# A change to a kernel

A Trainium2 kernel in raw Bass. Each change is traced through the code before it is run; then its result is given, and at the end why.

## The inputs

From the reference program:

~~~python
kernel_name = 'mk_gps_d1_gnn_r8_a14c37'
~~~

The reference program's inputs, by name, type and shape:

~~~text
x: float32 [1250, 768]
src: int32 [40000]
dst: int32 [40000]
L0_gnn_W1: float32 [768, 1024]
L0_gnn_a_src1: float32 [4, 256]
L0_gnn_a_dst1: float32 [4, 256]
L0_gnn_b1: float32 [1024]
L0_gnn_g1: float32 [1024]
L0_gnn_be1: float32 [1024]
L0_gnn_Wr1: float32 [768, 1024]
L0_gnn_br1: float32 [1024]
L0_gnn_W2: float32 [1024, 768]
L0_gnn_a_src2: float32 [1, 768]
L0_gnn_a_dst2: float32 [1, 768]
L0_gnn_b2: float32 [768]
L0_gnn_g2: float32 [768]
L0_gnn_be2: float32 [768]
L0_gnn_Wr2: float32 [1024, 768]
L0_gnn_br2: float32 [768]
L0_mix_W_qkv: float32 [768, 2304]
L0_mix_b_qkv: float32 [2304]
L0_mix_W_out: float32 [768, 768]
L0_mix_b_out: float32 [768]
L0_ffn_gate_w: float32 [768, 4]
L0_ffn_gate_b: float32 [4]
L0_ffn_gate_center: float32 [4]
L0_ffn_w1: float32 [4, 768, 384]
L0_ffn_b1: float32 [4, 384]
L0_ffn_w2: float32 [4, 384, 768]
L0_ffn_b2: float32 [4, 768]
~~~

## The kernel

This version passes the check below. Parts that the changes do not touch are left out, as marked.

~~~python
from contextlib import ExitStack
import concourse.bass as bass
from concourse import mybir
F32 = mybir.dt.float32
BF16 = mybir.dt.bfloat16
U16 = mybir.dt.uint16
I32 = mybir.dt.int32
ALU = mybir.AluOpType
ACT = mybir.ActivationFunctionType
AX_X = mybir.AxisListType.X
NEG = -1.0e30
KB = 256
N, D = 1250, 768
R = 125
T = N // R
KD = D // 128
HEADS, HID = 4, 256
HC = HEADS * HID
KH = HC // 128
EDGES = 40000
# ... lines 21 to 26 stand in the diff
GROUPS = [(0, 4), (4, 3), (7, 3)]
LN_EPS = 1e-5
MIX_EPS = 1e-6
class Shared:
    pass
class Chain:
    def __init__(self, eng, s):
        self.eng, self.sem, self.count = eng, s, 0
    def __call__(self, ins):
        self.count += 1
        ins.then_inc(self.sem, 1)
        self.eng.wait_ge(self.sem, self.count)
def area(m, kb, words, parts=128):
    return m.arena[0:parts, int(kb * KB):int(kb * KB) + words]
# ... lines 41 to 46 left out
def moments(dve, link, stats, t, src, mv, done):
    half = src.shape[1] // 2
    if t >= 2:
        dve.wait_ge(done, t - 1)
    dve.bn_stats(stats[0:R, t % 2, 0:6], src[:, 0:half]).then_inc(link.sem, 1)
# ... lines 52 to 54 left out
def mixer_phase(nc, m, io):
    X = area(m, 0, T * D, R).rearrange("p (t c) -> p t c", t=T)
    QT = area(m, 30, KD * N).rearrange("p (k n) -> p k n", k=KD)
    K = area(m, 60, T * D, R).rearrange("p (t c) -> p t c", t=T)
    V = area(m, 120, T * D, R).rearrange("p (t c) -> p t c", t=T)
    W_SLOT = [area(m, 150 + 9 * i, KD * 384).rearrange("p (k c) -> p k c", k=KD) for i in range(2)]
# ... lines 61 to 67 left out
    XNT, ps = m.XNT, m.ps
    x_in, w_in = m.sems("x_in", T), m.sems("w_qkv_in", 2)
    b_in, const_ok = m.sem("b_in"), m.sem("const_ok")
    mv_ok, sd_ok, xn_ok, xt_ok, xnt_ok, xb_ok = (m.sem(s) for s in ("mv_ok", "sd_ok", "xn_ok", "xt_ok", "xnt_ok", "xb_ok"))
    prod_ok, prod_out, min_ok, exp_ok, phi_ok = (m.sem(s) for s in ("prod_ok", "prod_out", "min_ok", "exp_ok", "phi_ok"))
    kv_ok, kvb_ok, y_ok, yt_ok, o_ok, o_out, res_out = (
        m.sem(s) for s in ("kv_ok", "kvb_ok", "y_ok", "yt_ok", "o_ok", "o_out", "res_out"))
    dve_own = m.sem("dve_own1")
    UNITS = ([("q", s, (i, j)) for s in range(2) for i in range(3) for j in range(3)]
             + [("k", s, t) for s in range(2) for t in range(T)] + [("v", s, t) for s in range(2) for t in range(T)])
# ... lines 78 to 81 left out
        kind, s, at = UNITS[u]
# ... lines 83 to 86 left out
    with nc.Block() as block:
        @block.sync
        def _(sp):
            for t in range(T):
                sp.dma_start(X[:, t, :], tile_rows(io.x, t)).then_inc(x_in[t], 16)
                if t < 2:
                    sp.dma_start(W_SLOT[t], slab_of(io.W_qkv, 384 * t, 384)).then_inc(w_in[t], 16)
            sp.dma_start(BROW, rows_of(io.b_qkv[D:3 * D])).then_inc(b_in, 16)
            sp.dma_start(BO, rows_of(io.b_out)).then_inc(b_in, 16)
            with nc.allow_non_contiguous_dma(reason="768 words, once"):
                sp.dma_start(BQ, io.b_qkv[0:D].rearrange("(k p) -> p k", p=128)).then_inc(b_in, 16)
            for i in range(2, 8):
                sp.wait_ge(prod_ok, units_to[i - 2])
                w = slab_of(io.W_qkv, 384 * i, 384) if i < 6 else slab_of(io.W_out, 384 * (i - 6), 384)
                sp.dma_start(W_SLOT[i % 2], w).then_inc(w_in[i % 2], 16)
            for t in range(T):
                sp.wait_ge(o_out, T + t + 1)
                sp.dma_start(tile_rows(m.res_d, t), X[:, t, :]).then_inc(res_out, 16)
            sp.wait_ge(res_out, 16 * T)
# ... lines 106 to 131 left out
        def _(act):
            def copy_xt(t):
                for j in range(2):
                    act.wait_ge(xt_ok, 2 * t + j + 1)
                    act.copy(XNT[:, 3 * j:3 * j + 3, R * t:R * t + R],
                             ps[:, 2 * (t % 2) + j, 0:3 * R].rearrange("p (k n) -> p k n", k=3)).then_inc(xnt_ok, 1)
            act.wait_ge(const_ok, 3)
            for t in range(T):
                act.wait_ge(mv_ok, t + 1)
                act.activation(m.sd[0:R, t:t + 1], m.mv[0:R, t, 1:2], ACT.Sqrt, bias=m.eps[0:R, :]).then_inc(sd_ok, 1)
                if t >= 1:
                    copy_xt(t - 1)
            copy_xt(T - 1)
            for u in range(NPHI):
                z = unit_out(u)
                act.wait_ge(min_ok, u + 1)
                tm = TM[u % 2][0:z.shape[0], 0:z.shape[1]]
                act.activation(tm, tm, ACT.Exp).then_inc(exp_ok, 1)
# ... lines 150 to 201 left out
        def _(pe):
            pe.wait_ge(const_ok, 7)
            for t in range(T):
                pe.wait_ge(xn_ok, t + 1)
                for j in range(2):
                    if t >= 2:
                        pe.wait_ge(xnt_ok, 2 * (t - 2) + j + 1)
                    for k in range(3):
                        tr = pe.transpose(ps[:, 2 * (t % 2) + j, R * k:R * k + R],
# ... lines 211 to 213 left out
            for u, (kind, s, at) in enumerate(UNITS):
# ... lines 215 to 219 left out
                for k in range(KD):
                    if kind == "q":
                        c, _ = SPANS[at[1]]
# ... lines 223 to 225 left out
                    mm = pe.matmul(ps[0:p, u % 4, 0:w], a, b, start=k == 0, stop=k == KD - 1)
                mm.then_inc(prod_ok, 1)
            pe.wait_ge(prod_out, len(UNITS))
            pe.wait_ge(phi_ok, NPHI)
            for j in range(KD):
# ... lines 231 to 235 left out
                for t in range(T):
                    mm = pe.matmul(ps[:, 4 + j % 2, 128:256], K[:, t, c], m.ones[0:R, :], start=t == 0, stop=t == T - 1)
                mm.then_inc(kv_ok, 1)
            for u in range(3 * KD):
                j, (c, w), b = u // 3, SPANS[u % 3], 2 * (u % 2)
# ... lines 241 to 246 left out
            for u in range(2 * T):
                s, t = divmod(u, T)
                pe.wait_ge(w_in[s], 16 * 4)
                if u >= 4:
                    pe.wait_ge(o_out, u - 3)
                for k in range(KD):
# ... lines 253 to 410 stand in the diff
        self.ngroups = heads * len(GROUPS)
        self.P = [area(m, 50 + 20 * i, T * 500, R).rearrange("p (t n) -> p t n", t=T) for i in range(2)]
        self.WK = [area(m, 171 + 2 * i, 500, R) for i in range(4)]
        self.DG = [area(m, 179 + 2 * i, 500, R) for i in range(2)]
        self.ASB = area(m, 183, N, R)
        self.JUNK = area(m, 188, N // 2, R).bitcast(BF16)
        self.MB = [area(m, 191 + 2 * i, 500, R) for i in range(2)]
        sm = area(m, 190.5, 128, R)
        self.MX, self.Z = sm[:, 0:T], sm[:, T:2 * T]
# ... lines 420 to 422 left out
        sem = {s: m.sem(f"{name}_{s}") for s in ("score_ok", "dg_ok", "spread_ok", "asb_ok", "max_ok", "lre_ok",
                                                 "mb_ok", "sub_ok", "e_ok", "p_ok", "agg_ok", "agg_out")}
        self.score_ok, self.dg_ok, self.spread_ok = sem["score_ok"], sem["dg_ok"], sem["spread_ok"]
        self.asb_ok, self.max_ok, self.mb_ok = sem["asb_ok"], sem["max_ok"], sem["mb_ok"]
        self.lre_ok, self.sub_ok, self.e_ok, self.p_ok = sem["lre_ok"], sem["sub_ok"], sem["e_ok"], sem["p_ok"]
        self.agg_ok, self.agg_out = sem["agg_ok"], sem["agg_out"]
# ... lines 429 to 436 left out
    def columns(self, g):
        t0, n = GROUPS[g % 3]
# ... lines 439 to 441 left out
    def pool_diagonal(self, pool, s):
# ... lines 443 to 447 left out
        else:
            h, t0, n = self.columns(s[1])
# ... lines 450 to 459 left out
    def pool(self, pool):
        for s in self.spreads[0:5]:
            self.pool_diagonal(pool, s)
        for g in range(self.ngroups):
            h, t0, n = self.columns(g)
            pool.wait_ge(self.mb_ok, g + 1)
            for t in range(T):
                at = T * g + t
# ... lines 468 to 475 left out
    def act_scores(self, act, h, j):
        c, w = SPANS[j]
        act.wait_ge(self.spread_ok, self.order[("as", h, j)] + 1)
        if h >= 1:
            act.wait_ge(self.max_ok, h)
        act.copy(self.ASB[:, c:c + w], self.m.ps[0:R, 2 + j % 2, 0:w]).then_inc(self.asb_ok, 1)
    def act(self, act):
        m = self.m
        def lrelu(g, t):
            h, t0, n = self.columns(g)
            at = T * g + t
            if at >= 4:
                act.wait_ge(self.p_ok, at - 3)
            act.activation(self.WK[at % 4][:, 0:R * n], m.ps[0:R, 4 + 2 * (g % 2), 0:R * n], ACT.Relu,
                           bias=m.AS8[:, h, t:t + 1], scale=0.8).then_inc(self.lre_ok, 1)
        for g in range(self.ngroups):
            h, t0, n = self.columns(g)
            act.wait_ge(self.spread_ok, self.order[("m", g)] + 1)
            act.copy(self.MB[g % 2][:, 0:R * n], m.ps[0:R, 5 + 2 * (g % 2), 0:R * n]).then_inc(self.mb_ok, 1)
            lrelu(g, 0)
            lrelu(g, 1)
            for t in range(T):
                at = T * g + t
                if t + 2 < T:
                    lrelu(g, t + 2)
                wk = self.WK[at % 4][:, 0:R * n]
                act.wait_ge(self.sub_ok, at + 1)
                act.activation(wk, wk, ACT.Exp, bias=m.AS2[:, h, t:t + 1]).then_inc(self.e_ok, 1)
                if g % 3 == 1 and h + 1 < self.heads and t in (3, 5, 7):
                    self.act_scores(act, h + 1, (t - 3) // 2)
# ... lines 506 to 513 stand in the diff
        dve.scalar_tensor_tensor(out=self.ADM[h % 2], in0=self.m.AD[:, h, :], scalar=0.2, in1=self.M, op0=ALU.mult,
                                 op1=ALU.subtract).then_inc(self.max_ok, 1)
    def dve(self, dve, link, finish):
        for t in range(T):
            self.dve_max_step(dve, link, 0, t)
        self.dve_maxima(dve, link, 0)
        for g in range(self.ngroups + 1):
# ... lines 521 to 524 left out
            if makes:
                h, t0, n = self.columns(g)
                if g >= 2:
                    dve.wait_ge(self.agg_ok, self.tiles_to(g - 1))
            for t in range(T):
                if makes:
                    at = T * g + t
                    dve.wait_ge(self.e_ok, at + 1)
                    dve.tensor_tensor(self.P[g % 2][:, t, 0:R * n], self.WK[at % 4][:, 0:R * n],
                                      self.m.C[:, t, R * t0:R * (t0 + n)], ALU.mult).then_inc(self.p_ok, 1)
# ... lines 535 to 541 left out
    def pe_spread(self, pe, s):
        m, i = self.m, self.order[s]
        pe.wait_ge(self.dg_ok, i + 1)
        if s[0] == "as":
            w, bank = SPANS[s[2]][1], 2 + s[2] % 2
            copied = 3 * s[1] + (1 if s[2] == 2 else 0)
            if copied:
                pe.wait_ge(self.asb_ok, copied)
        else:
            g = s[1]
            w, bank = R * self.columns(g)[2], 4 + 2 * (g % 2) + (s[0] == "m")
            if g >= 2:
                pe.wait_ge(*((self.mb_ok, g - 1) if s[0] == "m" else (self.lre_ok, T * (g - 1))))
        pe.matmul(m.ps[0:R, bank, 0:w], m.ones[0:R, 0:R], self.DG[i % 2][:, 0:w], start=True, stop=True)\
          .then_inc(self.spread_ok, 1)
    def pe(self, pe):
# ... lines 558 to 560 left out
        for g in range(self.ngroups):
            h, t0, n = self.columns(g)
# ... lines 563 to 565 left out
            for i in range(n):
# ... lines 567 to 569 left out
                for b in range(self.nb):
                    c, w = (0, self.width + 1) if self.nb == 1 else ((0, 384), (384, 385))[b]
                    bank = (tile % 2) * self.nb + b
                    for t in range(T):
                        if i == 0 and b == 0:
                            pe.wait_ge(self.p_ok, T * g + t + 1)
                        mm = pe.matmul(m.ps[0:R, bank, 0:w], self.P[g % 2][:, t, R * i:R * i + R],
                                       self.XL(h, t)[:, c:c + w], start=t == 0, stop=t == T - 1)
                mm.then_inc(self.agg_ok, 1)
                if g % 3 == 0 and h + 1 < self.heads and i < 3:
                    self.pe_spread(pe, ("as", h + 1, i))
def gat1_phase(nc, m, io):
    XL = area(m, 130, HEADS * T * (HID + 1), R).rearrange("p (h t c) -> p h t c", h=HEADS, t=T)
    H = area(m, 90, T * HC, R).rearrange("p (t c) -> p t c", t=T)
# ... lines 584 to 595 stand in the diff
            def store_r1(i):
# ... lines 597 to 602 stand in the diff
                if i >= 2:
                    sp.wait_ge(prod_ok, T * (i - 1))
                w = io.W1 if i < HEADS else io.Wr1
                sp.dma_start(W_SLOT[i % 2], slab_of(w, HID * (i % HEADS), HID)).then_inc(w_in[i % 2], 16)
                if i == 0:
                    sp.dma_start(A_ROWS[:, 0:HC], rows_of(io.a_src1.rearrange("h c -> (h c)"))).then_inc(a_in, 16)
                    sp.dma_start(A_ROWS[:, HC:2 * HC], rows_of(io.a_dst1.rearrange("h c -> (h c)"))).then_inc(a_in, 16)
            for i in range(HEADS - 2, HEADS):
                store_r1(i)
            for i in range(2):
# ... lines 613 to 649 stand in the diff
                link(dve.tensor_scalar(att.DEN[:, 0:1], ps[0:R, tile % 2, HID:HID + 1], 1e-16, None, ALU.add))
                link(dve.reciprocal(att.DEN[:, 1:2], att.DEN[:, 0:1]))
                dve.tensor_scalar(H[:, t, HID * h:HID * (h + 1)], ps[0:R, tile % 2, 0:HID], att.DEN[:, 1:2], None,
                                  ALU.mult).then_inc(att.agg_out, 1)
# ... lines 654 to 663 stand in the diff
                for k in range(KD):
# ... lines 665 to 670 stand in the diff
def gat2_phase(nc, m, io):
    H = area(m, 90, T * HC, R).rearrange("p (t c) -> p t c", t=T)
    H1T = area(m, 130, KH * N).rearrange("p (k n) -> p k n", k=KH)
    ROWS = area(m, 50, 4 * HC, R)
    R1 = [area(m, 66 + 4 * i, HC, R) for i in range(2)]
    WC = 256
    NS = D // WC
    W_SLOT = [area(m, 74 + 8 * i, KH * WC).rearrange("p (k c) -> p k c", k=KH) for i in range(2)]
    ST = [area(m, 195 + i, WC, R) for i in range(2)]
    XL = area(m, 90, T * (D + 1), R).rearrange("p (t c) -> p t c", t=T)
    A_ROWS = area(m, 120.25, 2 * D, R)
    TJ = area(m, 126.5, D, R)
    H2 = area(m, 127, T * D, R).rearrange("p (t c) -> p t c", t=T)
    ps = m.ps
    att = Attention(m, "gat2", 1, D, lambda h, t: XL[:, t, :])
    row_in, r1_in, w_in, a_in, ones_ok = m.sem("row1_in"), m.sems("r1_in", 2), m.sems("w2_in", 2), m.sem("a2_in"), m.sem("xl2_ones")
    hb_ok, rb_ok, mv_ok, sd_ok, h1_ok, ht_ok, h1t_ok = (
        m.sem(s) for s in ("hb_ok", "rb_ok", "mv1_ok", "sd1_ok", "h1_ok", "ht_ok", "h1t_ok"))
    prod_ok, prod_out, r2_out, own = m.sem("prod2_ok"), m.sem("prod2_out"), m.sems("r2_out", 2), m.sem("dve_own4")
    UNITS = [(s, t) for s in range(2 * NS) for t in range(T)]
    def row(i):
        return ROWS[:, HC * i:HC * (i + 1)]
    with nc.Block() as block:
        @block.sync
        def _(sp):
# ... lines 696 to 721 left out
        def _(pool):
            pool.wait_ge(row_in, 64)
            for t in range(T):
                pool.tensor_tensor(H[:, t, :], H[:, t, :], row(0), ALU.add).then_inc(hb_ok, 1)
                pool.wait_ge(r1_in[t % 2], 16 * (t // 2 + 1))
                pool.tensor_tensor(R1[t % 2], R1[t % 2], row(3), ALU.add).then_inc(rb_ok, 1)
            pool.wait_ge(ht_ok, 2 * T)
            pool.memset(XL[:, :, D:D + 1], 1.0).then_inc(ones_ok, 1)
            att.pool(pool)
# ... lines 731 to 737 left out
            def projections():
                for t in range(T):
                    act.wait_ge(mv_ok, t + 1)
                    act.activation(m.sd[0:R, t:t + 1], m.mv[0:R, t, 1:2], ACT.Sqrt, bias=m.eps[0:R, :]).then_inc(sd_ok, 1)
                    if t >= 1:
                        copy_h1(t - 1)
                copy_h1(T - 1)
                for u, (s, t) in enumerate(UNITS):
                    if u == T * NS:
                        for j in range(3):
                            att.act_scores(act, 0, j)
                    act.wait_ge(prod_ok, u + 1)
                    if s < NS:
                        act.copy(XL[:, t, WC * s:WC * (s + 1)], ps[0:R, u % 2, 0:WC]).then_inc(prod_out, 1)
                    else:
                        if u >= T * NS + 2:
                            act.wait_ge(r2_out[u % 2], 16 * ((u - T * NS) // 2))
                        act.copy(ST[u % 2], ps[0:R, u % 2, 0:WC]).then_inc(prod_out, 1)
# ... lines 756 to 818 left out
def ffn_phase(nc, m, io):
# ... lines 820 to 831 left out
    GW = area(m, 193.25, KD * E_FFN).rearrange("p (k e) -> p k e", k=KD)
    GB = area(m, 193.5, 2 * E_FFN, R)
    SC = area(m, 193.75, T * E_FFN, R).rearrange("p (t e) -> p t e", t=T)
    OH = area(m, 194, T * E_FFN, R).rearrange("p (t e) -> p t e", t=T)
# ... lines 836 to 839 left out
    ps = m.ps
    row_in, p_in, w1_in, w2_in, out_d = m.sem("row2_in"), m.sems("part_in", 2), m.sems("wf1_in", 2), m.sem("wf2_in"), m.sem("out_stored")
    rr_ok, hb_ok, mv_ok, sd_ok, x1_ok, mw_ok, sw_ok, xn_ok, xt_ok, x2_ok = (
        m.sem(s) for s in ("rr_ok", "hb2_ok", "mv2_ok", "sd2_ok", "x1_ok", "mw_ok", "sw_ok", "xn2_ok", "xt2_ok", "x2_ok"))
    gate_ok, oh_ok, oht_ps, oht_ok, sel_ok, mask_ps, mask_ok = (
        m.sem(s) for s in ("gate_ok", "oh_ok", "oht_ps", "oht_ok", "sel_ok", "mask_ps", "mask_ok"))
# ... lines 846 to 878 left out
        def _(pool):
            pool.wait_ge(row_in, 16 * 9)
            pool.tensor_tensor(row(3), row(3), row(2), ALU.add).then_inc(rr_ok, 1)
            pool.wait_ge(rr_ok, 1)
            for t in range(T):
                pool.tensor_tensor(H2[:, t, :], H2[:, t, :], row(0), ALU.add).then_inc(hb_ok, 1)
                pool.wait_ge(p_in[t % 2], 32 * (t // 2 + 1))
                pool.tensor_tensor(R2[t % 2], R2[t % 2], RES[t % 2], ALU.add).then_inc(rr_ok, 1)
                pool.wait_ge(rr_ok, 2 * t + 2)
                pool.tensor_tensor(R2[t % 2], R2[t % 2], row(3), ALU.add).then_inc(rr_ok, 1)
# ... lines 889 to 1020 left out
def gps_block(nc, args, out):
    ctx = ExitStack()
    with ctx:
        def sem(name):
            return ctx.enter_context(nc.semaphore(name))
# ... lines 1026 to 1028 left out
        m.sem, m.sems = sem, lambda name, n: [sem(f"{name}{i}") for i in range(n)]
        m.arena = sb("arena", [128, 205 * KB])
        m.ident, m.ones, m.eps = sb("ident", [128, 128]), sb("ones", [128, 128]), sb("eps", [128, 1])
# ... lines 1032 to 1034 left out
        m.AS, m.AD, m.AS2, m.AS8 = (sb(s, [R, HEADS, T]) for s in ("scores_src", "scores_dst", "src_02", "src_08"))
        m.ps = ctx.enter_context(nc.psum_tensor("ps", [128, 8, 512], F32))
        m.XNT = area(m, 90, KD * N).rearrange("p (k n) -> p k n", k=KD)
        m.C = area(m, 0, T * N // 2, R).bitcast(U16).rearrange("p (t n) -> p t n", t=T)
        m.MT = area(m, 24.5, T * N // 2, R).bitcast(BF16).rearrange("p (t n) -> p t n", t=T)
        m.res_d = nc.dram_tensor("res_scratch", (N, D), F32, kind="Internal").ap()
        m.r1_d = nc.dram_tensor("r1_scratch", (N, HC), F32, kind="Internal").ap()
        m.r2_d = nc.dram_tensor("r2_scratch", (N, D), F32, kind="Internal").ap()
        io = Shared()
        io.x, io.src, io.dst = args["x"], args["src"], args["dst"]
        io.W1, io.a_src1, io.a_dst1 = args["L0_gnn_W1"], args["L0_gnn_a_src1"], args["L0_gnn_a_dst1"]
        io.b1, io.g1, io.be1 = args["L0_gnn_b1"], args["L0_gnn_g1"], args["L0_gnn_be1"]
        io.Wr1, io.br1, io.W2 = args["L0_gnn_Wr1"], args["L0_gnn_br1"], args["L0_gnn_W2"]
        io.a_src2, io.a_dst2, io.b2 = args["L0_gnn_a_src2"], args["L0_gnn_a_dst2"], args["L0_gnn_b2"]
        io.g2, io.be2, io.Wr2 = args["L0_gnn_g2"], args["L0_gnn_be2"], args["L0_gnn_Wr2"]
        io.br2, io.W_qkv, io.b_qkv = args["L0_gnn_br2"], args["L0_mix_W_qkv"], args["L0_mix_b_qkv"]
        io.W_out, io.b_out, io.gate_w = args["L0_mix_W_out"], args["L0_mix_b_out"], args["L0_ffn_gate_w"]
        io.gate_b, io.gate_center, io.w1 = args["L0_ffn_gate_b"], args["L0_ffn_gate_center"], args["L0_ffn_w1"]
# ... lines 1053 to 1059 stand in the diff
def kernel(**inputs):
    import numpy as _np
    import concourse.bacc as _bacc
    from concourse import mybir as _mybir
# ... lines 1064 to 1066 left out
    for name in inputs:
        a = _np.ascontiguousarray(inputs[name])
        arrays[f"in_{name}_dram"] = a
        args[name] = nc.dram_tensor(f"in_{name}_dram", a.shape, _mybir.dt.from_np(a.dtype), kind="ExternalInput").ap()
    out = nc.dram_tensor("out_0_dram", (N, D), F32, kind="ExternalOutput").ap()
# ... lines 1072 to 1074 left out
~~~

## The check

Each version is built for the chip and then run in the instruction-level simulator with its race detector on. The run must end, and the outputs must be finite and agree with the reference within bounds. A version can fail by a data race, a semaphore race, a deadlock, NaN or inf, wrong values, a read of memory that it has not written, or a refusal by the build. The simulator fills memory that was never written with NaN and refuses most reads of bytes that still belong to an earlier tile.

## Change 1, to the kernel above

~~~diff
--- before.py
+++ after.py
@@ -21,6 +21,9 @@
 CH = 125
 QC = 4
 QUADS = EDGES // (CH * QC)
+WW = 50
+WINDOWS = N // WW
+RING = 4
 E_FFN, H_FFN = 4, 384
 KF = H_FFN // 128
 SPANS = [(0, 500), (500, 500), (1000, 250)]
@@ -253,158 +256,184 @@
                     mm = pe.matmul(ps[0:R, 4 + u % 4, 0:384], QT[:, k, R * t:R * t + R], W_SLOT[s][:, k, :],
                                    start=k == 0, stop=k == KD - 1)
                 mm.then_inc(o_ok, 1)
-def graph_phase(nc, m, io):
-    ES = area(m, 125, 2 * QC * CH, QUADS).rearrange("p (a e) -> p a e", a=2)
-    EF = area(m, 129, 2 * QC * CH, QUADS).rearrange("p (a e) -> p a e", a=2)
-    ET = area(m, 133, 2 * QC * QUADS, CH).rearrange("p (a k q) -> p a k q", a=2, k=QC)
-    IOTA = area(m, 136, N // 2, CH).bitcast(U16)
-    SRC1 = [area(m, 139 + 2.5 * i, N // 2, CH).bitcast(BF16) for i in range(QC)]
-    DST1 = [area(m, 149 + i / 4, 63, CH).bitcast(BF16)[:, 0:R] for i in range(QC)]
-    DIAG = area(m, 150, (2 * N - R + 1) // 2, R).bitcast(BF16)
-    CT = [area(m, 155 + 5 * i, N, R) for i in range(2)]
-    SM = area(m, 165, 128, QUADS)
-    BSTART = area(m, 166, T, QUADS)
-    QIDX = area(m, 167, 2, QUADS)
-    KEYS = area(m, 168, 2 * T, QUADS)
-    LOHI = area(m, 169, 2, T)
-    BOUNDS = area(m, 170, 2 * T, 1).bitcast(I32)
-    C, MT, ps = m.C, m.MT, m.ps
-    e_in, graph_const, ef_ok, et_ok, et_out, key_ok = (m.sem(s) for s in ("e_in", "graph_const", "ef_ok", "et_ok", "et_out", "key_ok"))
-    keyt_ok, lohi_ok, bound_ok, bounds_ok = (m.sem(s) for s in ("keyt_ok", "lohi_ok", "bound_ok", "bounds_ok"))
-    hot_ok, hot_free, ct_ps, ct_ok, mt_ok, c_tr, c_ok = (m.sem(s) for s in ("hot_ok", "hot_free", "ct_ps", "ct_ok", "mt_ok", "c_tr", "c_ok"))
-    dve_own = m.sem("dve_own2")
+class Graph:
     ROUNDS = [(0, 4), (4, 4), (8, 2)]
-    with nc.Block() as block:
-        @block.sync
-        def _(sp):
-            for i, v in enumerate((io.src, io.dst)):
-                sp.dma_start(ES[:, i, :].bitcast(I32), v.rearrange("(q e) -> q e", q=QUADS)).then_inc(e_in, 16)
-        @block.gpsimd
-        def _(pool):
-            pool.iota(IOTA, [[1, N]], base=0, channel_multiplier=0).then_inc(graph_const, 1)
-            pool.iota(BSTART, [[R, T]], base=0, channel_multiplier=0, allow_small_or_imprecise_dtypes=True).then_inc(graph_const, 1)
-            pool.iota(QIDX, [[1, 2]], base=0, channel_multiplier=1, allow_small_or_imprecise_dtypes=True).then_inc(graph_const, 1)
-            pool.memset(DIAG, 0.0).then_inc(graph_const, 1)
-            pool.wait_ge(graph_const, 4)
-            pool.tensor_copy(DIAG[:, N - R:N], m.ident[0:R, 0:R]).then_inc(graph_const, 1)
-            for b in range(T):
-                pool.wait_ge(ct_ok, 2 * b + 2)
-                pool.tensor_scalar(MT[:, b, :], CT[b % 2], 0.0, NEG, ALU.is_equal, ALU.mult).then_inc(mt_ok, 1)
-        @block.vector
-        def _(dve):
-            link = Chain(dve, dve_own)
-            dve.wait_ge(e_in, 32)
-            link(dve.tensor_copy(EF, ES.bitcast(I32)))
-            dve.engine_nop().then_inc(ef_ok, 1)
-            lo_d, hi_d, below = SM[:, 0:1], SM[:, 1:2], SM[:, 2:3]
-            is_in, tmp = SM[:, 16:26], SM[:, 32:42]
-            link(dve.tensor_reduce(lo_d, EF[:, 1, :], AX_X, ALU.min))
-            link(dve.tensor_reduce(hi_d, EF[:, 1, :], AX_X, ALU.max))
-            link(dve.tensor_scalar(below, lo_d, float(R), None, ALU.subtract))
-            dve.wait_ge(graph_const, 5)
-            link(dve.tensor_scalar(is_in, BSTART, below, None, ALU.is_gt))
-            link(dve.tensor_scalar(tmp, BSTART, hi_d, None, ALU.is_le))
-            link(dve.tensor_tensor(is_in, is_in, tmp, ALU.mult))
-            link(dve.tensor_scalar(KEYS[:, T:2 * T], is_in, QIDX[:, 1:2], None, ALU.mult))
-            link(dve.tensor_scalar(tmp, is_in, QIDX[:, 0:1], float(QUADS), ALU.mult, ALU.add))
-            link(dve.tensor_scalar(is_in, is_in, float(QUADS), None, ALU.mult))
-            dve.tensor_tensor(KEYS[:, 0:T], tmp, is_in, ALU.subtract).then_inc(key_ok, 1)
-            for a in range(2):
-                dve.wait_ge(et_ok, a + 1)
-                dve.tensor_copy(ET[:, a, :, :], ps[0:CH, a, 0:QC * QUADS].rearrange("p (k q) -> p k q", k=QC)).then_inc(et_out, 1)
-            dve.wait_ge(keyt_ok, 1)
-            link(dve.tensor_reduce(LOHI[:, 0:1], ps[0:T, 2, 0:QUADS], AX_X, ALU.min))
-            link(dve.tensor_reduce(LOHI[:, 1:2], ps[0:T, 2, QUADS:2 * QUADS], AX_X, ALU.max))
-            link(dve.tensor_scalar(LOHI[:, 0:1], LOHI[:, 0:1], float(QUADS - 1), None, ALU.min))
-            dve.scalar_tensor_tensor(out=LOHI[:, 1:2], in0=LOHI[:, 0:1], scalar=1.0, in1=LOHI[:, 1:2],
-                                     op0=ALU.add, op1=ALU.max).then_inc(lohi_ok, 1)
-            dve.wait_ge(bound_ok, 1)
-            dve.tensor_copy(BOUNDS, ps[0:1, 3, 0:2 * T]).then_inc(bounds_ok, 1)
-            dve.wait_ge(bounds_ok, 1)
-            dve.wait_ge(et_out, 2)
-            chunk = dve.alloc_register("dve_chunk")
-            dve.reg_mov(chunk, 0)
-            for b in range(T):
-                first = dve.value_load(BOUNDS[0:1, b:b + 1], min_val=0, max_val=QUADS - 1)
-                end = dve.value_load(BOUNDS[0:1, T + b:T + b + 1], min_val=1, max_val=QUADS)
-                with dve.Fori(first, end) as q:
-                    for k in range(QC):
-                        dve.reg_add(chunk, chunk, 1)
-                        dve.wait_ge(hot_free, chunk)
-                        dve.tensor_scalar(DST1[k], IOTA[:, R * b:R * b + R], ET[:, 1, k, bass.ds(q, 1)], None, ALU.is_equal)
-                        dve.tensor_scalar(SRC1[k], IOTA, ET[:, 0, k, bass.ds(q, 1)], None, ALU.is_equal).then_inc(hot_ok, 1)
-        @block.tensor
-        def _(pe):
-            pe.wait_ge(ef_ok, 1)
-            for a in range(2):
-                for k in range(QC):
-                    tr = pe.transpose(ps[0:CH, a, QUADS * k:QUADS * (k + 1)], EF[:, a, CH * k:CH * (k + 1)],
-                                      m.ident[0:QUADS, 0:QUADS])
-                tr.then_inc(et_ok, 1)
-            pe.wait_ge(key_ok, 1)
-            pe.transpose(ps[0:T, 2, 0:QUADS], KEYS[:, 0:T], m.ident[0:QUADS, 0:QUADS])
-            pe.transpose(ps[0:T, 2, QUADS:2 * QUADS], KEYS[:, T:2 * T], m.ident[0:QUADS, 0:QUADS]).then_inc(keyt_ok, 1)
-            pe.wait_ge(lohi_ok, 1)
-            for i in range(2):
-                mm = pe.matmul(ps[0:1, 3, T * i:T * (i + 1)], LOHI[:, i:i + 1], m.ident[0:T, 0:T], start=True, stop=True)
-            mm.then_inc(bound_ok, 1)
-            pe.wait_ge(bounds_ok, 1)
-            pe.wait_ge(graph_const, 5)
-            pe.wait_ge(et_out, 2)
-            pe.nop().then_inc(hot_free, QC)
-            def transposes(b):
-                for i, (t0, n) in enumerate(ROUNDS):
-                    at = 3 * b + i
-                    pe.wait_ge(ct_ok, 2 * b + 2)
-                    if at >= 2:
-                        pe.wait_ge(c_ok, at - 1)
-                    for t in range(n):
-                        tr = pe.transpose(ps[0:R, 6 + at % 2, R * t:R * t + R], CT[b % 2][:, R * (t0 + t):R * (t0 + t + 1)],
-                                          m.ident[0:R, 0:R])
-                    tr.then_inc(c_tr, 1)
-            chunk = pe.alloc_register("pe_chunk")
-            pe.reg_mov(chunk, 0)
-            for b in range(T):
-                first = pe.value_load(BOUNDS[0:1, b:b + 1], min_val=0, max_val=QUADS - 1)
-                end = pe.value_load(BOUNDS[0:1, T + b:T + b + 1], min_val=1, max_val=QUADS)
-                banks = [3 * (b % 2) + j for j in range(3)]
-                if b >= 2:
-                    pe.wait_ge(ct_ok, 2 * (b - 1))
-                for j, (c, w) in zip(banks, SPANS):
-                    pe.matmul(ps[0:R, j, 0:w], DIAG[:, N - R:N], DIAG[:, 0:w], start=True, stop=False)
-                with pe.Fori(first, end) as q:
-                    for k in range(QC):
-                        pe.reg_add(chunk, chunk, 1)
-                        pe.wait_ge(hot_ok, chunk)
-                        for j, (c, w) in zip(banks, SPANS):
-                            mm = pe.matmul(ps[0:R, j, 0:w], DST1[k], SRC1[k][:, c:c + w], start=False, stop=False)
-                        mm.then_inc(hot_free, 1)
-                for j, (c, w) in zip(banks, SPANS):
-                    at = N - R - R * b + c
-                    mm = pe.matmul(ps[0:R, j, 0:w], DIAG[:, N - R:N], DIAG[:, at:at + w], start=False, stop=True)
-                mm.then_inc(ct_ps, 1)
-                if b >= 1:
-                    transposes(b - 1)
-            transposes(T - 1)
-        @block.scalar
-        def _(act):
-            def copy_c(b):
-                for i, (t0, n) in enumerate(ROUNDS):
-                    at = 3 * b + i
-                    act.wait_ge(c_tr, at + 1)
-                    act.copy(C[:, t0:t0 + n, R * b:R * b + R],
-                             ps[0:R, 6 + at % 2, 0:R * n].rearrange("p (t n) -> p t n", t=n)).then_inc(c_ok, 1)
-            for b in range(T):
-                j = 3 * (b % 2)
-                act.wait_ge(ct_ps, b + 1)
-                if b >= 2:
-                    act.wait_ge(mt_ok, b - 1)
-                    act.wait_ge(c_tr, 3 * (b - 1))
-                act.copy(CT[b % 2][:, 0:1000].rearrange("p (j n) -> p j n", j=2), ps[0:R, j:j + 2, 0:500]).then_inc(ct_ok, 1)
-                act.copy(CT[b % 2][:, 1000:N], ps[0:R, j + 2, 0:250]).then_inc(ct_ok, 1)
-                if b >= 1:
-                    copy_c(b - 1)
-            copy_c(T - 1)
+    PER = 2 * R // WW
+    def __init__(self, m):
+        self.m = m
+        self.ES = area(m, 26, 2 * QC * CH, QUADS).rearrange("p (a e) -> p a e", a=2)
+        self.EF = area(m, 30, 2 * QC * CH, QUADS).rearrange("p (a e) -> p a e", a=2)
+        self.EA = area(m, 34, 2 * QC * CH, QUADS).rearrange("p (a e) -> p a e", a=2)
+        self.EK = area(m, 38, 2 * QC * CH, QUADS).rearrange("p (a e) -> p a e", a=2)
+        self.SM = area(m, 42, 128, QUADS)
+        self.WSTART = area(m, 43, WINDOWS, QUADS)
+        self.QIDX = area(m, 44, 2, QUADS)
+        self.KEYS = area(m, 45, 2 * WINDOWS, QUADS)
+        self.LOHI = area(m, 46, 2, WINDOWS)
+        self.CB = [area(m, 72 + 5 * i, T * 2 * R // 2, R).bitcast(BF16).rearrange("p (a d) -> p a d", a=T) for i in range(2)]
+        self.ET = area(m, 82, 2 * QC * QUADS, CH).rearrange("p (a k q) -> p a k q", a=2, k=QC)
+        self.IOTA = area(m, 87, WW * T // 2, CH).bitcast(U16)
+        self.IDB = area(m, 88, 63, R).bitcast(BF16)[:, 0:R]
+        self.BOUNDS = area(m, 88.5, 2 * WINDOWS, 1).bitcast(I32)
+        self.BIG = area(m, 89, 1, R)
+        self.KEY1 = area(m, 171, RING * QC * WW * T // 2, CH).bitcast(BF16).rearrange("p (s k c) -> p s k c", s=RING, k=QC)
+        self.B1 = area(m, 187, RING * QC * 64, CH).bitcast(BF16).rearrange("p (s k c) -> p s k c", s=RING, k=QC)[:, :, :, 0:R]
+        self.SHIFT = 2 * WW * T + T
+        self.DIAG = area(m, 191, (self.SHIFT + R * T + WW * T) // 2 + 1, R).bitcast(BF16)
+        self.e_in, self.const_ok, self.ef_ok, self.ek_ok, self.et_ok, self.et_out, self.key_ok = (
+            m.sem(s) for s in ("e_in", "graph_const", "ef_ok", "ek_ok", "et_ok", "et_out", "key_ok"))
+        self.keyt_ok, self.lohi_ok, self.bound_ok, self.bounds_ok = (
+            m.sem(s) for s in ("keyt_ok", "lohi_ok", "bound_ok", "bounds_ok"))
+        self.hot_ok, self.hot_free, self.count_ok, self.c_ok, self.cb_ok, self.mask_ps, self.mask_ok = (
+            m.sem(s) for s in ("hot_ok", "hot_free", "count_ok", "c_ok", "cb_ok", "gmask_ps", "gmask_ok"))
+    def bounds_of(self, eng, w):
+        B = self.BOUNDS
+        return (eng.value_load(B[0:1, w:w + 1], min_val=0, max_val=QUADS - 1),
+                eng.value_load(B[0:1, WINDOWS + w:WINDOWS + w + 1], min_val=1, max_val=QUADS))
+    def load(self, sp, io):
+        for i, v in enumerate((io.src, io.dst)):
+            sp.dma_start(self.ES[:, i, :].bitcast(I32), v.rearrange("(q e) -> q e", q=QUADS)).then_inc(self.e_in, 16)
+    def pool_constants(self, pool):
+        ok = self.const_ok
+        pool.iota(self.WSTART, [[WW, WINDOWS]], base=0, channel_multiplier=0, allow_small_or_imprecise_dtypes=True).then_inc(ok, 1)
+        pool.iota(self.QIDX, [[1, 2]], base=0, channel_multiplier=1, allow_small_or_imprecise_dtypes=True).then_inc(ok, 1)
+        pool.iota(self.IOTA, [[1, WW * T]], base=0, channel_multiplier=0).then_inc(ok, 1)
+        pool.memset(self.BIG, -NEG).then_inc(ok, 1)
+        pool.memset(self.DIAG, 0.0).then_inc(ok, 1)
+        pool.wait_ge(ok, 5)
+        pool.affine_select(out=self.DIAG, in_=self.DIAG, compare_op=ALU.not_equal, fill=1.0, base=-self.SHIFT,
+                           pattern=[[1, self.DIAG.shape[1]]], channel_multiplier=-T).then_inc(ok, 1)
+        pool.tensor_copy(self.IDB, self.m.ident[0:R, 0:R]).then_inc(ok, 1)
+    def dve_keys(self, dve, link):
+        EF, EA, EK, KEYS, LOHI, ps = self.EF, self.EA, self.EK, self.KEYS, self.LOHI, self.m.ps
+        dve.wait_ge(self.e_in, 32)
+        link(dve.tensor_copy(EF, self.ES.bitcast(I32)))
+        lo_d, hi_d, below = self.SM[:, 0:1], self.SM[:, 1:2], self.SM[:, 2:3]
+        is_in, tmp = self.SM[:, 16:16 + WINDOWS], self.SM[:, 64:64 + WINDOWS]
+        link(dve.tensor_reduce(lo_d, EF[:, 1, :], AX_X, ALU.min))
+        link(dve.tensor_reduce(hi_d, EF[:, 1, :], AX_X, ALU.max))
+        link(dve.tensor_scalar(below, lo_d, float(WW), None, ALU.subtract))
+        dve.wait_ge(self.const_ok, 3)
+        link(dve.tensor_scalar(is_in, self.WSTART, below, None, ALU.is_gt))
+        link(dve.tensor_scalar(tmp, self.WSTART, hi_d, None, ALU.is_le))
+        link(dve.tensor_tensor(is_in, is_in, tmp, ALU.mult))
+        link(dve.tensor_scalar(KEYS[:, WINDOWS:2 * WINDOWS], is_in, self.QIDX[:, 1:2], None, ALU.mult))
+        link(dve.tensor_scalar(tmp, is_in, self.QIDX[:, 0:1], float(QUADS), ALU.mult, ALU.add))
+        link(dve.tensor_scalar(is_in, is_in, float(QUADS), None, ALU.mult))
+        dve.tensor_tensor(KEYS[:, 0:WINDOWS], tmp, is_in, ALU.subtract).then_inc(self.key_ok, 1)
+        link(dve.tensor_scalar(EA[:, 1, :], EF[:, 0, :], float(R), None, ALU.is_ge))
+        for i in range(2, T):
+            link(dve.scalar_tensor_tensor(out=EA[:, i % 2, :], in0=EF[:, 0, :], scalar=float(R * i), in1=EA[:, (i - 1) % 2, :],
+                                          op0=ALU.is_ge, op1=ALU.add))
+        a = EA[:, (T - 1) % 2, :]
+        dve.scalar_tensor_tensor(out=EK[:, 0, :], in0=a, scalar=-float(R), in1=EF[:, 0, :], op0=ALU.mult, op1=ALU.add)\
+           .then_inc(self.ek_ok, 1)
+        dve.scalar_tensor_tensor(out=EK[:, 1, :], in0=EF[:, 1, :], scalar=float(T), in1=a, op0=ALU.mult, op1=ALU.add)\
+           .then_inc(self.ek_ok, 1)
+        dve.wait_ge(self.keyt_ok, 1)
+        link(dve.tensor_reduce(LOHI[:, 0:1], ps[0:WINDOWS, 4, 0:QUADS], AX_X, ALU.min))
+        link(dve.tensor_reduce(LOHI[:, 1:2], ps[0:WINDOWS, 4, QUADS:2 * QUADS], AX_X, ALU.max))
+        link(dve.tensor_scalar(LOHI[:, 0:1], LOHI[:, 0:1], float(QUADS - 1), None, ALU.min))
+        dve.scalar_tensor_tensor(out=LOHI[:, 1:2], in0=LOHI[:, 0:1], scalar=1.0, in1=LOHI[:, 1:2],
+                                 op0=ALU.add, op1=ALU.max).then_inc(self.lohi_ok, 1)
+        for a in range(2):
+            dve.wait_ge(self.et_ok, a + 1)
+            dve.tensor_copy(self.ET[:, a, :, :], ps[0:CH, 2 + a, 0:QC * QUADS].rearrange("p (k q) -> p k q", k=QC))\
+               .then_inc(self.et_out, 1)
+        dve.wait_ge(self.bound_ok, 1)
+        dve.tensor_copy(self.BOUNDS, ps[0:1, 5, 0:2 * WINDOWS]).then_inc(self.bounds_ok, 1)
+        dve.wait_ge(self.et_out, 2)
+        dve.wait_ge(self.bounds_ok, 1)
+    def dve_start(self, dve):
+        self.dve_quad, self.dve_slot = dve.alloc_register("dve_quad"), dve.alloc_register("dve_slot")
+        dve.reg_mov(self.dve_quad, 0)
+        dve.reg_mov(self.dve_slot, 0)
+    def dve_window(self, dve, w):
+        first, end = self.bounds_of(dve, w)
+        with dve.Fori(first, end) as q:
+            dve.reg_add(self.dve_quad, self.dve_quad, 1)
+            dve.wait_ge(self.hot_free, self.dve_quad)
+            slot = bass.ds(dve.snap(self.dve_slot, min_val=0, max_val=RING - 1), 1)
+            for k in range(QC):
+                dve.tensor_scalar(self.B1[:, slot, k, :], self.IOTA[:, 0:R], self.ET[:, 0, k, bass.ds(q, 1)], None, ALU.is_equal)
+                dve.tensor_scalar(self.KEY1[:, slot, k, :], self.IOTA, float(WW * T * w), self.ET[:, 1, k, bass.ds(q, 1)],
+                                  ALU.add, ALU.is_equal).then_inc(self.hot_ok, 1)
+            dve.reg_add(self.dve_slot, self.dve_slot, 1)
+            dve.reg_alu(self.dve_slot, self.dve_slot, RING - 1, ALU.bitwise_and)
+    def pe_keys(self, pe):
+        ps, ident, KEYS = self.m.ps, self.m.ident, self.KEYS
+        pe.wait_ge(self.key_ok, 1)
+        pe.transpose(ps[0:WINDOWS, 4, 0:QUADS], KEYS[:, 0:WINDOWS], ident[0:QUADS, 0:QUADS])
+        pe.transpose(ps[0:WINDOWS, 4, QUADS:2 * QUADS], KEYS[:, WINDOWS:2 * WINDOWS], ident[0:QUADS, 0:QUADS])\
+          .then_inc(self.keyt_ok, 1)
+    def pe_edges(self, pe):
+        ps, ident = self.m.ps, self.m.ident
+        for a in range(2):
+            pe.wait_ge(self.ek_ok, a + 1)
+            for k in range(QC):
+                tr = pe.transpose(ps[0:CH, 2 + a, QUADS * k:QUADS * (k + 1)], self.EK[:, a, CH * k:CH * (k + 1)],
+                                  ident[0:QUADS, 0:QUADS])
+            tr.then_inc(self.et_ok, 1)
+        pe.wait_ge(self.lohi_ok, 1)
+        for i in range(2):
+            mm = pe.matmul(ps[0:1, 5, WINDOWS * i:WINDOWS * (i + 1)], self.LOHI[:, i:i + 1], ident[0:WINDOWS, 0:WINDOWS],
+                           start=True, stop=True)
+        mm.then_inc(self.bound_ok, 1)
+    def pe_start(self, pe):
+        pe.nop().then_inc(self.hot_free, RING)
+        self.pe_chunk, self.pe_slot = pe.alloc_register("pe_chunk"), pe.alloc_register("pe_slot")
+        pe.reg_mov(self.pe_chunk, 0)
+        pe.reg_mov(self.pe_slot, 0)
+    def pe_window(self, pe, w):
+        if w == 0:
+            pe.wait_ge(self.bounds_ok, 1)
+            pe.wait_ge(self.const_ok, 7)
+        first, end = self.bounds_of(pe, w)
+        out = self.m.ps[0:R, 4 + w % 2, 0:WW * T]
+        if w >= 2:
+            pe.wait_ge(self.c_ok, w - 1)
+            pe.wait_ge(self.cb_ok, w - 1)
+        for i, t in enumerate(sorted({WW * w // R, (WW * w + WW - 1) // R})):
+            at = self.SHIFT - T * (R * t - WW * w) - t
+            pe.matmul(out, self.IDB, self.DIAG[:, at:at + WW * T], start=i == 0, stop=False)
+        with pe.Fori(first, end) as q:
+            slot = bass.ds(pe.snap(self.pe_slot, min_val=0, max_val=RING - 1), 1)
+            for k in range(QC):
+                pe.reg_add(self.pe_chunk, self.pe_chunk, 1)
+                pe.wait_ge(self.hot_ok, self.pe_chunk)
+                mm = pe.matmul(out, self.B1[:, slot, k, :].rearrange("p o b -> p (o b)"),
+                               self.KEY1[:, slot, k, :].rearrange("p o c -> p (o c)"), start=False, stop=False)
+            mm.then_inc(self.hot_free, 1)
+            pe.reg_add(self.pe_slot, self.pe_slot, 1)
+            pe.reg_alu(self.pe_slot, self.pe_slot, RING - 1, ALU.bitwise_and)
+        pe.matmul(out[:, 0:1], self.IDB, self.DIAG[:, 0:1], start=False, stop=True).then_inc(self.count_ok, 1)
+    def pe_turn(self, pe, pair):
+        pe.wait_ge(self.cb_ok, self.PER * (pair + 1))
+        for half in range(2):
+            for i, (t0, n) in enumerate(self.ROUNDS):
+                at = 3 * (2 * pair + half) + i
+                if at >= 2:
+                    pe.wait_ge(self.mask_ok, at - 1)
+                for t in range(n):
+                    mm = pe.matmul(self.m.ps[0:R, 6 + at % 2, R * t:R * t + R],
+                                   self.CB[pair % 2][:, t0 + t, R * half:R * half + R], self.IDB, start=True, stop=True)
+                mm.then_inc(self.mask_ps, 1)
+    def act_window(self, act, w):
+        pair, at = w // self.PER, WW * (w % self.PER)
+        counts = self.m.ps[0:R, 4 + w % 2, 0:WW * T].rearrange("p (d a) -> p a d", a=T)
+        act.wait_ge(self.count_ok, w + 1)
+        if w % self.PER == 0 and pair >= 2:
+            act.wait_ge(self.mask_ps, 6 * (pair - 1))
+        act.copy(self.CB[pair % 2][:, :, at:at + WW], counts).then_inc(self.cb_ok, 1)
+        act.copy(self.m.C[:, :, WW * w:WW * (w + 1)], counts).then_inc(self.c_ok, 1)
+    def act_mask(self, act, pair):
+        act.wait_ge(self.const_ok, 4)
+        for half in range(2):
+            for i, (t0, n) in enumerate(self.ROUNDS):
+                at = 3 * (2 * pair + half) + i
+                act.wait_ge(self.mask_ps, at + 1)
+                act.activation(self.m.MT[:, 2 * pair + half, R * t0:R * (t0 + n)], self.m.ps[0:R, 6 + at % 2, 0:R * n],
+                               ACT.Relu, bias=self.BIG, scale=NEG).then_inc(self.mask_ok, 1)
 class Attention:
     def __init__(self, m, name, heads, width, XL):
         self.m, self.heads, self.width, self.XL = m, heads, width, XL
@@ -506,8 +535,8 @@
     def dve_max_step(self, dve, link, h, t):
         if t == 0:
             dve.wait_ge(self.asb_ok, 3 * (h + 1))
-        link(dve.tensor_tensor_reduce(out=self.JUNK, in0=self.m.MT[:, t, :], in1=self.ASB, scale=1.0, scalar=2 * NEG,
-                                      op0=ALU.add, op1=ALU.max, accum_out=self.MX[:, t:t + 1]))
+        link(dve.tensor_tensor_reduce(out=self.JUNK, in0=self.ASB, in1=self.m.MT[:, t, :], scale=1.0, scalar=2 * NEG,
+                                      op0=ALU.subtract, op1=ALU.max, accum_out=self.MX[:, t:t + 1]))
     def dve_maxima(self, dve, link, h):
         link(dve.tensor_tensor(self.Z, self.MX, self.m.AD[:, h, :], ALU.add))
         link(dve.scalar_tensor_tensor(out=self.M, in0=self.Z, scalar=0.2, in1=self.Z, op0=ALU.mult, op1=ALU.max))
@@ -584,12 +613,30 @@
     W_SLOT = [area(m, 60 + 6 * i, KD * HID).rearrange("p (k c) -> p k c", k=KD) for i in range(2)]
     A_ROWS = area(m, 50, 2 * HC, R)
     TJ = area(m, 58, HID, R)
-    ST = [area(m, 195 + i, HID, R) for i in range(2)]
+    ST = [area(m, 196 + i, HID, R) for i in range(2)]
     XNT, ps = m.XNT, m.ps
+    graph = Graph(m)
     att = Attention(m, "gat1", HEADS, HID, lambda h, t: XL[:, h, t, :])
     a_in, ones_ok, w_in = m.sem("a1_in"), m.sem("xl1_ones"), m.sems("w1_in", 2)
     prod_ok, prod_out, r1_out, own = m.sem("prod1_ok"), m.sem("prod1_out"), m.sems("r1_out", 2), m.sem("dve_own3")
     UNITS = [(s, t) for s in range(2 * HEADS) for t in range(T)]
+    STEPS, last = [], len(UNITS)
+    for u in range(len(UNITS)):
+        STEPS.append(("unit", u))
+        if u == 1:
+            STEPS.append(("keys", 0))
+        if u == 3:
+            STEPS.append(("edges", 0))
+        done = sum(1 for s in STEPS if s[0] == "window")
+        if done < WINDOWS and 2 * (u - 4) >= 5 * done:
+            STEPS.append(("window", done))
+            if done % graph.PER == 1 and done >= graph.PER:
+                STEPS.append(("turn", done // graph.PER - 1))
+            if done == WINDOWS - 1:
+                last = u
+        if u == last + 2:
+            STEPS.append(("turn", T // 2 - 1))
+            STEPS.append(("scores", 0))
     with nc.Block() as block:
         @block.sync
         def _(sp):
@@ -597,6 +644,7 @@
                 for u in range(T * i, T * (i + 1)):
                     sp.wait_ge(prod_out, T * HEADS + u + 1)
                     sp.dma_start(m.r1_d[u % T * R:(u % T + 1) * R, HID * i:HID * (i + 1)], ST[u % 2]).then_inc(r1_out[u % 2], 16)
+            graph.load(sp, io)
             for i in range(2 * HEADS):
                 if i - 2 >= HEADS:
                     store_r1(i - 2 - HEADS)
@@ -613,37 +661,57 @@
                 sp.wait_ge(r1_out[i], 16 * T * HEADS // 2)
         @block.gpsimd
         def _(pool):
+            graph.pool_constants(pool)
             pool.memset(XL[:, :, :, HID:HID + 1], 1.0).then_inc(ones_ok, 1)
             att.pool(pool)
         @block.scalar
         def _(act):
-            def projections():
-                for u, (s, t) in enumerate(UNITS):
-                    if u == T * HEADS:
-                        for j in range(3):
-                            att.act_scores(act, 0, j)
-                    act.wait_ge(prod_ok, u + 1)
-                    if s < HEADS:
-                        act.copy(XL[:, s, t, 0:HID], ps[0:R, u % 2, 0:HID]).then_inc(prod_out, 1)
-                    else:
-                        if u >= T * HEADS + 2:
-                            act.wait_ge(r1_out[u % 2], 16 * ((u - T * HEADS) // 2))
-                        act.copy(ST[u % 2], ps[0:R, u % 2, 0:HID]).then_inc(prod_out, 1)
-            projections()
+            def copy_unit(u):
+                s, t = UNITS[u]
+                act.wait_ge(prod_ok, u + 1)
+                if s < HEADS:
+                    act.copy(XL[:, s, t, 0:HID], ps[0:R, u % 2, 0:HID]).then_inc(prod_out, 1)
+                else:
+                    if u >= T * HEADS + 2:
+                        act.wait_ge(r1_out[u % 2], 16 * ((u - T * HEADS) // 2))
+                    act.copy(ST[u % 2], ps[0:R, u % 2, 0:HID]).then_inc(prod_out, 1)
+            for kind, i in STEPS:
+                if kind == "unit":
+                    copy_unit(i)
+                elif kind == "window":
+                    graph.act_window(act, i)
+                elif kind == "turn":
+                    graph.act_mask(act, i)
+                elif kind == "scores":
+                    for j in range(3):
+                        att.act_scores(act, 0, j)
             att.act(act)
         @block.vector
         def _(dve):
             link = Chain(dve, own)
+            def scores(u):
+                h, t = UNITS[u]
+                dve.wait_ge(prod_out, u + 1)
+                for i, col in ((0, m.AS), (1, m.AD)):
+                    c = HC * i + HID * h
+                    link(dve.tensor_tensor_reduce(out=TJ, in0=XL[:, h, t, 0:HID], in1=A_ROWS[:, c:c + HID], scale=1.0,
+                                                  scalar=0.0, op0=ALU.mult, op1=ALU.add, accum_out=col[:, h, t:t + 1]))
+                if t == T - 1:
+                    dve.tensor_scalar(m.AS8[:, h, :], m.AS[:, h, :], 0.8, None, ALU.mult)
+                    dve.tensor_scalar(m.AS2[:, h, :], m.AS[:, h, :], 0.2, None, ALU.mult).then_inc(att.score_ok, 1)
+            graph.dve_keys(dve, link)
+            graph.dve_start(dve)
             dve.wait_ge(a_in, 32)
-            for h in range(HEADS):
-                for t in range(T):
-                    dve.wait_ge(prod_out, T * h + t + 1)
-                    for i, col in ((0, m.AS), (1, m.AD)):
-                        c = HC * i + HID * h
-                        link(dve.tensor_tensor_reduce(out=TJ, in0=XL[:, h, t, 0:HID], in1=A_ROWS[:, c:c + HID], scale=1.0,
-                                                      scalar=0.0, op0=ALU.mult, op1=ALU.add, accum_out=col[:, h, t:t + 1]))
-                dve.tensor_scalar(m.AS8[:, h, :], m.AS[:, h, :], 0.8, None, ALU.mult)
-                dve.tensor_scalar(m.AS2[:, h, :], m.AS[:, h, :], 0.2, None, ALU.mult).then_inc(att.score_ok, 1)
+            scored = 0
+            for w in range(WINDOWS):
+                graph.dve_window(dve, w)
+                until = min(STEPS[STEPS.index(("window", w)) - 1][1] + 1 if w else 0, T * HEADS)
+                for u in range(scored, until):
+                    scores(u)
+                scored = max(scored, until)
+            for u in range(scored, T * HEADS):
+                scores(u)
+            dve.wait_ge(graph.mask_ok, 3 * T)
             def finish(tile):
                 h, t = divmod(tile, T)
                 dve.wait_ge(att.agg_ok, tile + 1)
@@ -654,10 +722,8 @@
             att.dve(dve, link, finish)
         @block.tensor
         def _(pe):
-            for u, (s, t) in enumerate(UNITS):
-                if u == T * HEADS:
-                    for j in range(3):
-                        att.pe_spread(pe, ("as", 0, j))
+            def unit(u):
+                s, t = UNITS[u]
                 pe.wait_ge(w_in[s % 2], 16 * (s // 2 + 1))
                 if u >= 2:
                     pe.wait_ge(prod_out, u - 1)
@@ -665,6 +731,21 @@
                     mm = pe.matmul(ps[0:R, u % 2, 0:HID], XNT[:, k, R * t:R * t + R], W_SLOT[s % 2][:, k, :],
                                    start=k == 0, stop=k == KD - 1)
                 mm.then_inc(prod_ok, 1)
+            graph.pe_start(pe)
+            for kind, i in STEPS:
+                if kind == "unit":
+                    unit(i)
+                elif kind == "keys":
+                    graph.pe_keys(pe)
+                elif kind == "edges":
+                    graph.pe_edges(pe)
+                elif kind == "window":
+                    graph.pe_window(pe, i)
+                elif kind == "turn":
+                    graph.pe_turn(pe, i)
+                elif kind == "scores":
+                    for j in range(3):
+                        att.pe_spread(pe, ("as", 0, j))
             pe.wait_ge(prod_out, len(UNITS))
             pe.wait_ge(ones_ok, 1)
             att.pe(pe)
@@ -1053,7 +1134,6 @@
         io.fb1, io.w2, io.fb2 = args["L0_ffn_b1"], args["L0_ffn_w2"], args["L0_ffn_b2"]
         io.out = out
         mixer_phase(nc, m, io)
-        graph_phase(nc, m, io)
         gat1_phase(nc, m, io)
         gat2_phase(nc, m, io)
         ffn_phase(nc, m, io)
~~~

### Trace

1. The hunks, in order.
 - Constants: `WW = 50`, `WINDOWS = 25`, `RING = 4`.
 - `graph_phase` with its own block becomes class `Graph`, working inside gat1's block. It adds SBUF areas at 26-46, 72-89 and 171-196 KB, PSUM banks 2-7, and semaphores `hot_ok`, `hot_free`, `count_ok`, `cb_ok`, `c_ok`, `gmask_*`.
 - `dve_max_step`: swaps operands and subtracts, for a mask of +1e30.
 - gat1 areas: `ST` moves to 196, and a `STEPS` list is added.
 - gat1 sp: `graph.load`. Pool: `pool_constants` before the ones memset and `att.pool`.
 - gat1 act, vector and tensor: windows, turns and scores are interleaved with the units.
 - `gps_block`: the `graph_phase` call goes.

2. Self loops in a window. `at = self.SHIFT - T * (R * t - WW * w) - t`, with SHIFT = 1010. The select puts 1.0 at x = 1010 + 10p. For w=0, t=0, at = 1010, so partition p lands in column 10p. For w=2 (destinations 100-149), t=0 gives at 2010 and t=1 gives 1010-250-1 = 759; p=0 then lands in column 251 = 10*25+1, destination 125, tile 1. For w=24, t=9: 1010-10*(1125-1200)-9 = 1751. Reads lie within 751..2510 of 2762 elements. Correct.

3. Do DIAG and ST overlap? DIAG holds (1010+1250+500)//2+1 = 1381 words, from word 48896 to 50277. `ST[0]` starts at 196*256 = 50176, so 101 words overlap. The overlap is element 2560 upward, above the last element read, 2509. The write order is also closed: ACT first writes ST at unit 40, after `act.wait_ge(self.count_ok, w + 1)` for window 0, and PE issued that window after `pe.wait_ge(self.const_ok, 7)`. No fault.

4. Keys and mask. EK[0] = src - 125a and EK[1] = 10*dst + a. The comparison is IOTA + 500w; at w=24 the largest value is 12499, exact in fp32. The window count is out[src local, 10*d + a], and the rearrangement gives C[src local, a, dst], the layout the old code wrote. `pe_turn` multiplies by IDB to put the destination on partitions. Relu(-1e30*count + 1e30) is 1e30 for zero and 0 otherwise, and the new subtract matches it. BIG is the fourth increment, and `act_mask` waits for 4. Values hold.

5. Areas under MT (24.5-48.9): ES, EF, EA, EK, SM, WSTART, QIDX, KEYS, LOHI. The first MT write waits for `mask_ps` 1, which follows `cb_ok` 5, hence windows 0-4, hence `bounds_ok` and the end of `dve_keys`. PE's EK and LOHI reads precede `bound_ok`. Closed. CB ends at 81.88, ET at 84.5, IOTA at 87.98 and BIG just past 89, all below XNT at 90.

6. PSUM banks. Units use 0 and 1, edge transposes 2 and 3, keys and bounds 4 and 5, windows 4 and 5, turns 6 and 7. Window 0 waits for `bounds_ok`, after DVE has read banks 4 and 5. Window w >= 2 waits for `c_ok` and `cb_ok` at w-1, so ACT has finished with that bank. Turns wait for `mask_ok` at-1. The spreads reuse banks 2 and 3 after the `et_out` copies. Separate banks satisfy the bank x quadrant rule of the Trainium skill's PSUM page.

7. Can the schedule deadlock? Window d enters when 2(u-4) >= 5d: d=0 at u=4, d=1 at u=7, d=14 at u=39, d=24 at u=64. Turns come after windows 6, 11, 16 and 21, then after unit 66. ACT window 10 needs `mask_ps` 6, supplied by turn 0. Window 20 needs 18, supplied by turn 2 after window 16. DVE runs window w, then scores up to that step's unit, whose copies ACT makes before window w. `hot_free` starts at 4, so DVE leads by at most four quads. No cycle.

8. Ring slots. KEY1 takes 4*4*250 = 4000 words at 171 KB. Slot 0 is 171-174.9, slot 1 174.9-178.8, slot 2 178.8-182.7, slot 3 182.7-186.6. B1 takes 187-191. The attention object in the same block has `self.DG = [area(m, 179 + 2 * i, 500, R) for i in range(2)]`, that is 179-180.95 and 181-182.95; WK at 171-179; ASB at 183-187.9; MB at 191-195. Which of these can be written while windows still run?

9. ASB is written by ACT in step "scores" after unit 66, past `count_ok` 25, so KEY1 and B1 are dead. JUNK and the small areas are written by DVE after `dve.wait_ge(graph.mask_ok, 3 * T)`. WK and MB follow spreads that PE issues later. These close.

10. DG is written by Pool. `att.pool` begins `for s in self.spreads[0:5]: self.pool_diagonal(pool, s)`. Its body is left out. Its input is the score column data, and the printed producer signal is `score_ok`, incremented in `scores(u)` at t == T-1. The first two diagonals use fresh DG slots (`self.DG[i % 2]`), so a reuse wait on `spread_ok` has nothing to wait for.

11. When does `score_ok` rise? Head 0 needs scores(9). Window 2 enters at u=9, so `until` = 10 there and `score_ok` is 1 before window 3. Even if the hidden wait were for all four heads, scores(39) runs after window 14 (u=39, until 40), so `score_ok` is 4 before window 15. Each later window runs at least one quad, since LOHI's end is at least first+1. In the old code the ring did not exist in this block, so an early diagonal met no other user.

12. The collision follows. Pool writes DG[0] and DG[1], 179-182.95, while DVE writes KEY1 slots 2 and 3 and PE reads them in the remaining windows. `slot` cycles 0..3 from `dve_slot`, so slot 2 recurs every four quads. Nothing printed in Pool's stream waits on `hot_free`, `count_ok` or `mask_ok` before `att.pool(pool)`; `pool_constants` waits only on its own count. In the other direction, DVE and PE in windows never wait on `dg_ok`. PE's matching spread comes only after unit 66, so DG data must also survive the later windows, and KEY1 writes land on it. The Trainium skill's overview page says that engines run in parallel and synchronize only through semaphores.

13. Remaining places. DVE writes `B1[:, slot, k, :]`, shaped [125,1,125], from a [125,125] input. Whether the builder accepts the extra unit dimension is not decided by the printed lines; the element counts agree. Matmul operands are bf16 on both sides, and the rearrangement removes the unit dimension. Pool touches no PSUM.

14. Weighing. The DG and KEY1 overlap occurs on any schedule where the early diagonals depend on scores alone, and no `score_ok` threshold postpones it beyond the windows. Damaged scores or counts would follow too, but the unordered pair should be reported first. The remaining doubt is the hidden body of `pool_diagonal` and the shape question of step 13. The forecast is a data race between Pool's early diagonals and the one-hot ring.

Verdict before the run: it fails with a data race (chance of passing: 8 in 100).

### Result

The version failed with a data race.

~~~text
RaceCondition: Single-core race (core 0)
WRITE(arena) without proper synchronization with prior op READ(arena) which is PE instruction #883, but this WRITE is only synchronized with PE instructions through #870.
Prior Instruction I-7787 :  PE Matmult out=[dt.float32@ps_set+2048:[[4096, 125], [1, 500]]] in=[dt.bfloat16@arena_set:R[PE_tmp_7777][[104960, 125], [1, 500]], dt.bfloat16@arena_set:R[PE_tmp_7785][[104960, 125], [1, 125]]] start_tensor_calc=False stop_tensor_calc=False tile_size=(128, 128) tile_position=(0, 0) 
Current Instruction I-1886 :  PL TensorTensor wait:S[gat1_score_ok]>=1 out=[dt.float32@arena_set+45824:[[52480, 125], [1, 500]]] in=[dt.float32@ident_set:[[128, 125], [0, 4], [1, 125]], dt.float32@scores_src_set:[[40, 125], [1, 4], [0, 125]]] op=AluOpType.mult  update:S[gat1_dg_ok]++1
~~~

## Trying a fix

Step 12 found it: Pool's write at arena+45824, word 179 * 256, is `DG[0]`, held by `gat1_score_ok` alone, while PE #883 reads the one-hot ring. Pool must wait until the last window's matmuls finish, and `count_ok` at `WINDOWS` says so.

~~~diff
--- before.py
+++ after.py
@@ -664,4 +664,5 @@
             graph.pool_constants(pool)
             pool.memset(XL[:, :, :, HID:HID + 1], 1.0).then_inc(ones_ok, 1)
+            pool.wait_ge(graph.count_ok, WINDOWS)
             att.pool(pool)
         @block.scalar
~~~

The 25th `count_ok` follows every ring read on PE, and `hot_ok` orders DVE's ring writes before those reads, so both kinds of access precede the diagonals. No window, turn or score needs Pool after `pool_constants`; the first `dg_ok` wait comes after unit 66, so no cycle arises. The remaining risk is a fault hidden in later windows, the masks or left-out attention lines. Checked areas and banks close, which makes a pass likely. Chance of passing: 88 in 100.

The patched version passed the check.

The pass confirms that ordering the early diagonals after `count_ok` 25 leaves no reported race or deadlock (not run on a chip). It cures the fault in both directions and gives up building those diagonals during the windows. Moving `DG` to about 198 KB would likely keep that overlap, if no left-out area lies there. "No window, turn or score needs Pool" holds for `scores(u)`, but step "scores" waits for `dg_ok`.

## Why change 1 failed

Two buffers may share SBUF words only if, at each change from one to the other, the last use of those words through one is ordered before their next write through the other. Between engines inside one block that takes a semaphore, or a chain of them; the skill's overview says engines synchronize only through semaphores. Before the change, the end of `graph_phase`'s own block stood between the one-hot buffers and Pool's diagonals. A chip would be harmed: keys in use could be overwritten, and later key writes could damage a diagonal before its spread.

The trace in hindsight. The forecast was right. Steps 8, 11 and 12 decided it.

One detail is false, in step 2: "Reads lie within 751..2510". The closing matmul reads `self.DIAG[:, 0:1]`, element 0. Step 3's closure still holds, because that element lies outside the words shared with `ST[0]`.

Step 10 rested on the left-out body of `pool_diagonal`; the message confirms a wait on `gat1_score_ok` at 1. Step 13's doubt about the unit dimension is settled for the build and the check, since the patched version keeps those operands and passes.

To carry over. When a phase is merged into another phase's block, compare its buffers with every buffer of that block, early prefetch writes on other engines included. For each overlap, find what orders the two uses now that the block boundary is gone, or move one of the buffers.
